# A change to a kernel

A Trainium2 kernel in raw Bass. Each change is traced through the code before it is run; then its result is given, and at the end why.

## The inputs

From the reference program:

~~~python
kernel_name = 'mk_vit_tower_d1_tok_img1024_r4_b172aa'
~~~

The reference program's inputs, by name, type and shape:

~~~text
x: float32 [8, 256, 256, 1]
L0_tok_Wa: float32 [1024, 1]
L0_tok_ba: float32 [1]
L0_tok_Wd1: float32 [3072, 3]
L0_tok_bd1: float32 [3]
L0_tok_Wd2: float32 [12288, 3]
L0_tok_bd2: float32 [3]
L0_tok_Wd3: float32 [49152, 3]
L0_tok_bd3: float32 [3]
L0_attn_A: float32 [64]
L0_attn_Wb: float32 [256, 64]
L0_attn_bb: float32 [64]
L0_attn_Wc: float32 [64, 256]
L0_attn_bc: float32 [256]
L0_attn_Wd: float32 [256, 256]
L0_attn_bd: float32 [256]
L0_attn_Wdelta: float32 [256, 64]
L0_attn_bdelta: float32 [64]
L0_ffn_clip_x: float32 [1]
L0_ffn_clip_down: float32 [1]
L0_ffn_w_gate: float32 [704, 256]
L0_ffn_w_up: float32 [704, 256]
L0_ffn_w_down: float32 [256, 704]
~~~

## The kernel

This version passes the check below. Parts that the changes do not touch are left out, as marked.

~~~python
from contextlib import ExitStack
import concourse.bass as bass
from concourse import mybir
def build_tower(nc, x, dot_weights, mixer_weights, channel_params, row_params, gate_rows, up_rows, down_rows, out):
    fp32, bf16, i16 = mybir.dt.float32, mybir.dt.bfloat16, mybir.dt.int16
    ALU, ACT, AX = mybir.AluOpType, mybir.ActivationFunctionType, mybir.AxisListType
    ABSMAX = bass.bass_isa.ReduceOp.absmax
    P = 128
    IMAGES, T, C, _ = x.shape
    HALVES = 2
    B = IMAGES // HALVES
    S = P // B
    R = T // S
    CH = C // P
    HID = P // 2
    INTER = down_rows.shape[2] - HID
    NT = INTER // P
    REST = INTER - NT * P
    TILES = NT + 1
    BLK = 512
    NBLK = HALVES * P * R // BLK
    TPB = BLK // P
    PAIR = B // 2 * T
    QMAX = 127.0
    EPS = 1e-5
    NW = 10
    A_, V_, H_, D_ = range(4)
    REF_ORDER = (H_, V_, D_)
    with ExitStack() as ctx:
        def sb(name, shape, dt=fp32):
            return ctx.enter_context(nc.sbuf_tensor(name, shape, dt))
        def sem(name):
            return ctx.enter_context(nc.semaphore(name))
        class Arena:
            def __init__(self, name, floats):
                self.tensor, self.floats, self.at = sb(name, [P, floats]), floats, 0
            def take(self, shape, dt=fp32, size=4):
# ... lines 38 to 47 left out
                sizes = dict(zip(names, shape[1:]))
                return v.rearrange(f"p ({' '.join(names)}) -> p {' '.join(names)}", **sizes) if len(names) > 1 else v
            def clear(self):
                self.at = 0
# ... lines 52 to 54 left out
        state_mem = Arena("state_mem", (7 * HALVES + 4 + 2 * HALVES) * PAIR)
# ... lines 56 to 136 left out
        diag = sb("diag", [P, CH, P])
        dn_row = sb("dn_row", [P, C])
        out_row = sb("out_row", [P, C])
        sig = sb("sig", [P, 3, 2])
        xmax = sb("xmax", [P, 3])
# ... lines 142 to 148 left out
        xq = state_mem.take([P, HALVES, R, C], bf16, 2)
        xqT = state_mem.take([P, NBLK, CH, BLK], bf16, 2)
        NU = NBLK * NT + NBLK // 2
        SIL, UPS = 5, 2
        silu = state_mem.take([P, SIL, BLK])
        early.clear()
        act = early.take([P, NU, BLK])
        amax = sb("amax", [P, NU // 2])
        amaxg = sb("amaxg", [P, NU // 2])
        amax1 = sb("amax1", [P, 1])
        ascale = sb("ascale", [P, 1])
        ainv = sb("ainv", [P, 1])
        raw.clear()
        act_i = raw.take([P, NU, BLK], i16, 2)
        up_s = raw.take([P, UPS, BLK])
        middle.clear()
        act_q = middle.take([P, NU, BLK], bf16, 2)
        WARM = (14, 20, 31, 6)
        NPAIR = HALVES * R // 2
        state_mem.clear()
        scaled = state_mem.take([P, 4, 2 * C])
        early.clear()
        res = early.take([P, NPAIR, 2 * C])
        bank = [ctx.enter_context(nc.psum_tensor(f"bank{n}", [P, 512], fp32)) for n in range(8)]
        OWN = [4, 0]
        def own(half, k):
            return bank[OWN[half] + k]
        def xq_bank(k, c):
            n = 6 + c if k == 0 else 6 + (k + 1) % 2
            at = 0 if k == 0 else c * BLK
            return bank[n][:, :].bitcast(bf16)[:, at:at + BLK]
        def down_bank(n, i):
            return bank[0 if (n, i) == (NPAIR - 1, 1) else n]
        x_in = [sem(f"x_in{n}") for n in range(3)]
        wT_in = sem("wT_in")
# ... lines 184 to 187 left out
        dve_seq, act_seq = sem("dve_seq"), sem("act_seq")
# ... lines 189 to 209 left out
        xqT_dve_ready, up_out, pool_act_ready = sem("xqT_dve_ready"), sem("up_out"), sem("pool_act_ready")
        acti_ready, actq_ready = sem("acti_ready"), sem("actq_ready")
        down_done, scaled_ready, res_ready = sem("down_done"), sem("scaled_ready"), sem("res_ready")
        dve_res_ready, stored = sem("dve_res_ready"), sem("stored")
        class Steps:
            def __init__(self, engine, semaphore):
                self.engine, self.semaphore, self.n = engine, semaphore, 0
            def mark(self, instruction):
                self.n += 1
                instruction.then_inc(self.semaphore, 1)
                return self.n
            def wait(self, n):
                self.engine.wait_ge(self.semaphore, n)
            def link(self, instruction):
                self.wait(self.mark(instruction))
        units = []
        for k in range(NBLK):
            units += [(t, k, None) for t in range(NT)]
            if k % 2:
                units.append((NT, k - 1, k))
        unit_of = {}
        for u, (t, k0, k1) in enumerate(units):
            unit_of[t, k0] = u
            if k1 is not None:
                unit_of[t, k1] = u
        UNITS_BY_BLOCK = [sum(1 for _, k0, k1 in units if max(k0, k1 or 0) <= k) for k in range(NBLK)]
        QUANT_ORDER, BLOCK_DONE = [], {}
        for k in range(NBLK):
            if k % 2 == 0:
                QUANT_ORDER.append(unit_of[NT, k])
            QUANT_ORDER += [unit_of[t, k] for t in range(NT)]
            BLOCK_DONE[k] = len(QUANT_ORDER)
        ROUND_ON_DVE = QUANT_ORDER[0:6:2] + QUANT_ORDER[6::3]
        POOL_PAIRS = (0, 1, 2, 3, 4)
        POOL_UNITS = (1, 3, 5, 7, 9, 11, 13, 15, 17, 19)
        def pool_units(n):
            return sum(1 for u in range(n) if u in POOL_UNITS)
        def dve_units(n):
            return n - pool_units(n)
        block = ctx.enter_context(nc.Block())
        @block.sync
        def _(sp_eng):
# ... lines 252 to 263 left out
            on_dve = 0
            for n in range(NPAIR):
                for cut in ((slice(0, 2 * C),) if n < NPAIR - 1 else (slice(0, C), slice(C, 2 * C))):
                    if n in POOL_PAIRS:
                        sp_eng.wait_ge(res_ready, POOL_PAIRS.index(n) + 1)
                    else:
                        on_dve += 1
                        sp_eng.wait_ge(dve_res_ready, on_dve)
                    sp_eng.dma_start(ov[n // (R // 2)][n % (R // 2)][:, cut], res[:, n, cut]).then_inc(stored, 16)
            sp_eng.wait_ge(stored, 16 * (NPAIR + 1))
        @block.gpsimd
        def _(pool):
            seq = Steps(pool, pool_seq)
            seq.mark(nc.gpsimd.memset(ident[:, :], 0.0))
            seq.link(nc.gpsimd.memset(ones[:, :], 1.0))
            nc.gpsimd.affine_select(out=ident[:, :], in_=ident[:, :], compare_op=ALU.not_equal, fill=1.0, base=0,
# ... lines 280 to 285 left out
            seq.link(nc.gpsimd.memset(strip_mask[:, :, :], 0.0))
            for level, (lo, hi) in enumerate(((0, 3), (3, 6), (6, NW))):
                for b in range(B):
                    step = seq.mark(nc.gpsimd.affine_select(
                        out=strip_mask[:, lo:hi, :], in_=strip_mask[:, lo:hi, :], compare_op=ALU.not_equal,
                        fill=0.5 ** (level + 1), base=-S * b, pattern=[[0, hi - lo], [-1, S]], channel_multiplier=1))
                    seq.wait(step)
            seq.mark(nc.gpsimd.memset(minus_half[:, :], -0.5))
            for k, scale in enumerate((0.25, 0.0625, 0.015625, 0.015625)):
                seq.mark(nc.gpsimd.memset(level_scale[:, k:k + 1], scale))
            seq.mark(nc.gpsimd.memset(ones3[:, :], 1.0))
            seq.link(nc.gpsimd.memset(restart[:, :], 1.0))
            seq.link(nc.gpsimd.memset(restart[:, 0:PAIR:T], 0.0))
# ... lines 299 to 312 left out
            for k in range(3):
                seq.link(nc.gpsimd.tensor_scalar(bsel[:, k, :], bpart[:, k, :], row_of3[:, k:k + 1], None, ALU.mult))
            seq.link(nc.gpsimd.tensor_tensor(bsel[:, 0, :], bsel[:, 0, :], bsel[:, 1, :], ALU.add))
            nc.gpsimd.tensor_tensor(bias3[:, :], bsel[:, 0, :], bsel[:, 2, :], ALU.add).then_inc(bias3_ready, 1)
            def inverse_std(n):
                norm, half = divmod(n, HALVES)
                pool.wait_ge(var_ready, n + 1)
                nc.gpsimd.tensor_tensor(rstd[:, norm, half, :], var[:, norm, half, :], minus_half[:, :],
                                        ALU.pow).then_inc(rstd_ready, 1)
# ... lines 322 to 324 left out
            nc.gpsimd.partition_all_reduce(gmax[:, :], xmax[:, :], P, ABSMAX).then_inc(gmax_ready, 1)
            for m, u in enumerate(POOL_UNITS):
                pool.wait_ge(silu_ready, u + 1)
                pool.wait_ge(up_out, m + 1)
                nc.gpsimd.tensor_tensor(act[:, u, :], up_s[:, m % UPS, :], silu[:, u % SIL, :],
                                        ALU.mult).then_inc(pool_act_ready, 1)
            pool.wait_ge(amax_ready, NU // 2)
            nc.gpsimd.partition_all_reduce(amaxg[:, :], amax[:, :], P, ABSMAX).then_inc(amaxg_ready, 1)
            for n in POOL_PAIRS:
# ... lines 334 to 339 left out
        def _(pe):
            def transpose(dst, src, eye):
                return nc.tensor.transpose(dst, src, eye)
            def keep_warm(count, into):
                for _ in range(count):
                    nc.tensor.matmul(into[:, :], ident16[:, :], restart[:, 0:PAIR // 2].bitcast(bf16), start=True, stop=True)
            def bands_transposed(half):
                pieces = [band[0][:, half, b, r * P:(r + 1) * P] for b in REF_ORDER for r in range(4)]
                pieces += [band[1][:, half, b, :] for b in REF_ORDER]
                pieces += [band[2][:, half, :, :].rearrange("p b n -> p (b n)")]
                for n, piece in enumerate(pieces):
                    if n == 0:
                        pe.wait_ge(bands[half], 1)
# ... lines 353 to 359 left out
            def dots(half):
                lg = own(half, 0)
                pe.wait_ge(wT_in, 16)
                for b in range(3):
                    pe.wait_ge(bT_ready[half], b + 1)
                    for r in range(4):
                        nc.tensor.matmul(lg[:, 0:3 * S], bandT[:, half, 4 * b + r, :],
                                         wT1[:, b, :, r::4], start=(b + r == 0), stop=(b == 2 and r == 3))
                pe.wait_ge(bT_ready[half], 4)
                for b in range(3):
# ... lines 370 to 373 left out
            def logits(half):
                if half == 0:
                    pe.wait_ge(rows_sem, 16)
                    pe.wait_ge(consts, 1)
                pe.wait_ge(part_ready, half + 1)
                lz = own(half, 0)[:, NW * S:NW * S + NW]
                nc.tensor.matmul(lz, same_image[:, :], part[:, half, :], start=True, stop=False)
                nc.tensor.matmul(lz, ones[0:1, :], bias10, start=False, stop=True).then_inc(logits_done, 1)
            def ffn_weights_transposed():
                for n in range(36):
# ... lines 384 to 390 left out
                    if kind < 2:
                        src = (wg_q, wu_q)[kind][:, t, c * P:(c + 1) * P]
                    else:
                        src = wdn_q[:, c, t * P:(t + 1) * P]
                    dst = own(0, n // 8 % 4)[:, :].bitcast(bf16)[:, (n % 8) * P:(n % 8 + 1) * P]
# ... lines 396 to 404 left out
            def xn_transposed(half, g):
                for c in range(CH):
                    for i in range(4):
                        r = 4 * g + i
                        if half == 1 and r >= R - 2:
                            pe.wait_ge(xn_late_ready, r - R + 3)
                        else:
                            pe.wait_ge(xn_ready, half * R + r + 1)
                        last = transpose(own(half, 2 * g + c)[:, i * P:(i + 1) * P],
                                         xn[:, half, r, c * P:(c + 1) * P], ident[:, :])
                    last.then_inc(xnT_psum, 1)
            def projections(half):
                if half == 0:
                    pe.wait_ge(mixer_in, 16)
                pe.wait_ge(xnT_ready, 4 * half + 4)
                for k, w in enumerate((wdel_t, wb_t)):
                    for pair in range(2):
                        for c in range(CH):
                            last = nc.tensor.matmul(own(half, k)[pair * HID:(pair + 1) * HID, :], w[:, c, :],
                                                    xnT[:, half, c, pair * PAIR:(pair + 1) * PAIR],
                                                    start=(c == 0), stop=(c == CH - 1))
                    last.then_inc(proj_done, 1)
            MIX = [2, 3, 0, 1]
            def mix_direct(half, banks):
                for n in banks:
                    if n == 2:
                        pe.wait_ge(relu_ready, half + 1)
                    if n == 3:
                        pe.wait_ge(bbar_ready, half + 1)
                    for i in range(2):
                        for c in range(CH):
                            nc.tensor.matmul(own(half, MIX[n])[:, i * C:(i + 1) * C], xnT[:, half, c, 2 * n + i::R],
                                             wd_t[:, c, :], start=(i == 0 and c == 0), stop=False,
                                             skip_group_check=True)
            def mix_state(half, banks):
# ... lines 440 to 451 left out
            def xq_transposed(k):
# ... lines 453 to 459 left out
                for c in range(CH):
                    dst = xq_bank(k, c)
                    for i in range(TPB):
                        half, r = divmod(k * TPB + i, R)
                        last = transpose(dst[:, i * P:(i + 1) * P],
                                         xq[:, half, r, c * P:(c + 1) * P], ident16[:, :])
                    if c == CH - 1 or k == 0:
                        last.then_inc(xqT_psum, 1)
            def gate_up(u):
# ... lines 469 to 474 left out
                for kind, done in ((0, gate_done), (1, up_done)):
                    if u >= 3:
                        if kind == 0:
                            pe.wait_ge(silu_ready, u - 2)
                        elif u - 3 in POOL_UNITS:
                            pe.wait_ge(up_out, pool_units(u - 2))
                        else:
                            pe.wait_ge(act_ready, dve_units(u - 2))
                    dst = bank[2 * (u % 3) + kind]
                    for n, k in enumerate((k0,) if k1 is None else (k0, k1)):
                        for c in range(CH):
                            w = wqT[:, 12 * kind + 2 * t + c, :]
                            if k1 is None:
                                last = nc.tensor.matmul(dst[:, :], w, xqT[:, k, c, :], start=(c == 0), stop=(c == CH - 1))
                            else:
                                last = nc.tensor.matmul(dst[n * REST:(n + 1) * REST, :], w[:, 0:REST],
                                                        xqT[:, k, c, :], start=(c == 0), stop=(c == CH - 1))
                    last.then_inc(done, 1)
            wdT = wqT[:, 24:36, :].rearrange("p (t c) n -> p t (c n)", c=CH)
            def down_tile(n, i, t, start, stop):
                k = 2 * n // TPB
                q = (2 * n + i) % TPB
                rows = slice(0, P) if t < NT else slice((k % 2) * REST, (k % 2 + 1) * REST)
                return nc.tensor.matmul(down_bank(n, i)[:, i * C:(i + 1) * C],
                                        act_q[rows, unit_of[t, k], q * P:(q + 1) * P], wdT[rows, t, :],
                                        start=start, stop=stop, skip_group_check=True)
            def down_first_block():
                for m, t in enumerate((NT, *range(NT))):
                    pe.wait_ge(actq_ready, m + 1)
                    for n in range(TPB // 2):
                        for i in range(2):
                            last = down_tile(n, i, t, start=(m == 0 and i == 0), stop=(m == NT))
                        if m == NT:
                            last.then_inc(down_done, 1)
            def down(n):
                pe.wait_ge(actq_ready, BLOCK_DONE[2 * n // TPB])
                for i in range(2):
                    if (n, i) == (NPAIR - 1, 1):
                        pe.wait_ge(scaled_ready, 1)
                    for t in range(TILES):
                        last = down_tile(n, i, t, start=(t == 0), stop=(t == NT))
                    if i == 1 or n == NPAIR - 1:
                        last.then_inc(down_done, 1)
            pe.wait_ge(ident_ready, 1)
            pe.wait_ge(x_in[0], 16)
# ... lines 520 to 545 left out
            xq_transposed(0)
            for k in range(NBLK):
                first = UNITS_BY_BLOCK[k - 1] if k else 0
                for u in range(first, UNITS_BY_BLOCK[k]):
                    if u == first + 2 and k + 1 < NBLK:
                        xq_transposed(k + 1)
                    gate_up(u)
            keep_warm(WARM[2], bank[7])
            down_first_block()
            for n in range(TPB // 2, NPAIR):
                down(n)
        @block.scalar
        def _(sc):
            seq = Steps(sc, act_seq)
            def coefficients():
                sc.wait_ge(col_in, 16)
                seq.mark(nc.scalar.activation(acol[:, 3:4], cols[:, 0:1], ACT.Relu))
                seq.link(nc.scalar.activation(acol[:, 0:1], cols[:, 0:1], ACT.Abs))
                seq.link(nc.scalar.activation(acol[:, 1:2], acol[:, 0:1], ACT.Exp, scale=-1.0))
                nc.scalar.activation(sig[:, 0, :], cols[:, 3:5], ACT.Exp, scale=-1.0).then_inc(clip_e, 1)
                nc.scalar.activation(acol[:, 2:3], acol[:, 1:2], ACT.Ln, bias=1.0).then_inc(acol_a, 1)
            def bands_out(half, groups):
                for g in groups:
                    sc.wait_ge(bT_psum[half], g + 1)
                    nc.scalar.activation(bandT[:, half, 4 * g:4 * g + 4, :].rearrange("p n q -> p (n q)"),
                                         own(half, g)[:, :], ACT.Copy).then_inc(bT_ready[half], 1)
            def softmax_exp(half):
                sc.wait_ge(z_ready, half + 1)
                nc.scalar.activation(ez[:, half, :], zc[:, half, :], ACT.Exp).then_inc(ez_ready, 1)
            def scale_vertical(half):
                sc.wait_ge(wts_ready, half + 1)
                for n in (2, 1, 0):
                    nc.scalar.activation(vband[n][:, half, :], band[n][:, half, V_, :], ACT.Copy,
                                         scale=wts[:, half, 3 * n + 1:3 * n + 2]).then_inc(v_ready, 1)
            def quantise_weights(kind):
                if kind == 0:
                    sc.wait_ge(winv_ready, 1)
                if kind < 2:
                    for t in range(TILES):
                        last = nc.scalar.activation((wg_i, wu_i)[kind][:, t, :], (wg_f, wu_f)[kind][:, t, :], ACT.Copy,
                                                    scale=winv[:, kind, t:t + 1])
                else:
                    for c in range(CH):
                        last = nc.scalar.activation(wdn_i[:, c, :], wdn_f[:, c, :], ACT.Copy, scale=winv[:, 2, c:c + 1])
                last.then_inc(wi_ready, 1)
            def ffn_weights_out(groups):
                for g in groups:
                    n = min(8, 36 - 8 * g)
                    sc.wait_ge(wqT_psum, g + 1)
                    nc.scalar.activation(wqT[:, 8 * g:8 * g + n, :].rearrange("p n q -> p (n q)"),
                                         own(0, g % 4)[:, :].bitcast(bf16)[:, 0:n * P], ACT.Copy).then_inc(wqT_ready, 1)
                if 4 in groups:
                    sc.wait_ge(dn_psum, 1)
                    nc.scalar.activation(dn_row[:, :], own(0, 1)[:, 0:C], ACT.Copy).then_inc(wqT_ready, 1)
            def normalise(norm, half, rows):
                sc.wait_ge(nmr_ready, norm * HALVES + half + 1)
                for r in rows:
                    nc.scalar.activation(xn[:, half, r, :], h[:, half, r, :], ACT.Identity,
                                         bias=nmr[:, norm, half, r:r + 1],
                                         scale=rstd[:, norm, half, r:r + 1]).then_inc(xn_ready, 1)
            def xn_out(half):
                for g in range(2):
                    for c in range(CH):
                        k = 2 * g + c
                        sc.wait_ge(xnT_psum, 4 * half + k + 1)
                        dst = xnT[:, half, c, :].rearrange("p (q r) -> p r q", r=R)[:, 4 * g:4 * g + 4, :]
                        nc.scalar.activation(dst, own(half, k)[:, :].rearrange("p (r q) -> p r q", r=4),
                                             ACT.Copy).then_inc(xnT_ready, 1)
            def softplus(half):
                sc.wait_ge(proj_done, 2 * half + 1)
                step = seq.mark(nc.scalar.activation(za[:, half, :], own(half, 0)[:, :], ACT.Abs, bias=cols[:, 2:3]))
                nc.scalar.activation(relu[:, half, :], own(half, 0)[:, :], ACT.Relu, bias=cols[:, 2:3]).then_inc(relu_ready, 1)
                seq.wait(step)
                seq.link(nc.scalar.activation(za[:, half, :], za[:, half, :], ACT.Exp, scale=-1.0))
                nc.scalar.activation(sp[:, half, :], za[:, half, :], ACT.Ln, bias=1.0).then_inc(sp_ready, 1)
            def decay_rate(half):
                sc.wait_ge(delta_ready, half + 1)
                if half == 0:
                    sc.wait_ge(acol_ready, 1)
                nc.scalar.activation(rate[:, :], delta[:, :], ACT.Copy, scale=acol[:, 4:5]).then_inc(rate_ready, 1)
            def decays(half):
                sc.wait_ge(alog_ready, half + 1)
                v = lambda t: t[:, half, :].rearrange("p (a t) -> p a t", t=T)
                nc.scalar.activation(v(edn)[:, :, 1:T], v(alog)[:, :, 0:T - 1], ACT.Exp, scale=-1.0).then_inc(edn_ready, 1)
                nc.scalar.activation(eup[:, half, :], alog[:, half, :], ACT.Exp).then_inc(eup_ready, 1)
# ... lines 631 to 658 left out
            def xq_out(k):
                sc.wait_ge(xqT_psum, k + 2)
                nc.scalar.activation(xqT[:, k, :, :].rearrange("p c t -> p (c t)"),
                                     bank[6 + (k + 1) % 2][:, :].bitcast(bf16), ACT.Copy).then_inc(xqT_ready, 1)
            sc.wait_ge(xinv_ready, 1)
            nc.scalar.activation(xq_i[:, 0, TPB:R, :], xn[:, 0, TPB:R, :], ACT.Copy, scale=xinv[:, :]).then_inc(xqi_ready, 1)
            sc.wait_ge(xqT_psum, 1)
            nc.scalar.activation(xqT[:, 0, 0, :], xq_bank(0, 0), ACT.Copy).then_inc(xqT_ready, 1)
            sc.wait_ge(gscale_ready, 1)
            for u, (t, k0, k1) in enumerate(units):
                if u - 2 in UNITS_BY_BLOCK[0:2]:
                    xq_out(2 + UNITS_BY_BLOCK.index(u - 2))
                sc.wait_ge(gate_done, u + 1)
                if u >= SIL:
                    if u - SIL in POOL_UNITS:
                        sc.wait_ge(pool_act_ready, pool_units(u - SIL + 1))
                    else:
                        sc.wait_ge(act_ready, dve_units(u - SIL + 1))
                nc.scalar.activation(silu[:, u % SIL, :], bank[2 * (u % 3)][:, :], ACT.Silu,
# ... lines 678 to 685 left out
            sc.wait_ge(ainv_ready, 1)
            for u in QUANT_ORDER:
                if u not in ROUND_ON_DVE:
                    nc.scalar.activation(act_i[:, u, :], act[:, u, :], ACT.Copy, scale=ainv[:, :]).then_inc(acti_ready, 1)
        @block.vector
        def _(dve):
            seq = Steps(dve, dve_seq)
            tt, ts, stt = nc.vector.tensor_tensor, nc.vector.tensor_scalar, nc.vector.scalar_tensor_tensor
            def analyse_level(n, half):
                rows, width = R >> n, C >> (n + 1)
                lh = lohi[n]
                if n == 0:
                    src = xt[:, half, :, :]
                    for q in range(2 if half == 0 else 1):
                        dve.wait_ge(x_in[q if half == 0 else 2], 16)
                        rr = slice(q * R // 2, (q + 1) * R // 2) if half == 0 else slice(0, R)
                        tt(lh[:, 0, rr, :], src[:, rr, 0::2], src[:, rr, 1::2], ALU.add)
                        step = seq.mark(tt(lh[:, 1, rr, :], src[:, rr, 0::2], src[:, rr, 1::2], ALU.subtract))
                else:
                    src = band[n - 1][:, half, A_, :].rearrange("p (r c) -> p r c", r=rows)
                    tt(lh[:, 0, :, :], src[:, :, 0::2], src[:, :, 1::2], ALU.add)
                    step = seq.mark(tt(lh[:, 1, :, :], src[:, :, 0::2], src[:, :, 1::2], ALU.subtract))
                seq.wait(step)
                dst = band[n][:, half, :, :].rearrange("p b (r c) -> p b r c", c=width)
                for op, lo in ((ALU.subtract, H_), (ALU.add, A_)):
# ... lines 711 to 714 left out
            def own_strips(half):
                if half == 0:
                    dve.wait_ge(consts, 1)
                    nc.vector.tensor_copy(ident16[:, :], ident[:, :])
                dve.wait_ge(dots_done, half + 1)
                seq.link(tt(picked[:, half, :, :].rearrange("p j s -> p (j s)"), own(half, 0)[:, 0:NW * S],
                            strip_mask[:, :, :].rearrange("p j s -> p (j s)"), ALU.mult))
                nc.vector.tensor_reduce(part[:, half, :], picked[:, half, :, :], AX.X, ALU.add).then_inc(part_ready, 1)
            def shifted_logits(half):
                dve.wait_ge(logits_done, half + 1)
                lz = own(half, 0)[:, NW * S:NW * S + NW]
                l9 = lz[:, 0:9].rearrange("p (l j) -> p l j", j=3)
                seq.mark(ts(zc[:, half, 9:10], lz[:, 9:10], -1.0, None, ALU.mult))
                seq.link(nc.vector.tensor_reduce(top[:, half, :], l9, AX.X, ALU.max))
                tt(zc[:, half, 0:9].rearrange("p (l j) -> p l j", j=3), l9,
                   top[:, half, :].unsqueeze(2).to_broadcast([P, 3, 3]), ALU.subtract).then_inc(z_ready, 1)
            def band_weights(half):
                dve.wait_ge(ez_ready, half + 1)
                e9 = ez[:, half, 0:9].rearrange("p (l j) -> p l j", j=3)
                seq.mark(ts(den[:, half, 3:4], ez[:, half, 9:10], 1.0, None, ALU.add))
                seq.link(nc.vector.tensor_reduce(den[:, half, 0:3], e9, AX.X, ALU.add))
                seq.link(nc.vector.reciprocal(rden[:, half, :], den[:, half, :]))
                seq.link(tt(rscl[:, half, :], rden[:, half, :], level_scale[:, :], ALU.mult))
                tt(wts[:, half, :].rearrange("p (l j) -> p l j", j=3), e9,
                   rscl[:, half, 0:3].unsqueeze(2).to_broadcast([P, 3, 3]), ALU.mult).then_inc(wts_ready, 1)
                dve.wait_ge(wts_ready, half + 1)
                seq.mark(ts(avg3[:, half, :], band[2][:, half, A_, :], rscl[:, half, 3:4], None, ALU.mult))
                seq.link(ts(wneg[:, half, :], wts[:, half, :], -1.0, None, ALU.mult))
            def synthesise_level(n, half):
                width = C >> (n + 1)
                bandv = band[n][:, half, :, :].rearrange("p b (r c) -> p b r c", c=width)
                avg = rec[n + 1] if n < 2 else avg3[:, half, :].unsqueeze(1)
                dst = syn[n]
                vert = vband[n][:, half, :].rearrange("p (r c) -> p r c", c=width)
                for odd, w in enumerate((wts, wneg)):
                    stt(dst[:, 0, odd::2, :], bandv[:, H_, :, :], w[:, half, 3 * n:3 * n + 1], avg, ALU.mult, ALU.add)
                dve.wait_ge(v_ready, 3 * half + 3 - n)
                for odd, w in enumerate((wts, wneg)):
                    step = seq.mark(stt(dst[:, 1, odd::2, :], bandv[:, D_, :, :], w[:, half, 3 * n + 2:3 * n + 3], vert,
                                        ALU.mult, ALU.add))
                seq.wait(step)
                full = rec[n] if n else h[:, half, :, :]
                tt(full[:, :, 0::2], dst[:, 0, :, :], dst[:, 1, :, :], ALU.add)
                seq.link(tt(full[:, :, 1::2], dst[:, 0, :, :], dst[:, 1, :, :], ALU.subtract))
            def moments(norm, half, n):
                return seq.mark(nc.vector.bn_stats(stats[:, norm, half, 2 * n:2 * n + 2, :].rearrange("p r k -> p (r k)"),
                                                   h[:, half, 2 * n:2 * n + 2, :].rearrange("p r c -> p c r")))
            def variances(norm, half, step):
                seq.wait(step)
                ts(var[:, norm, half, :], stats[:, norm, half, :, 2], 1.0 / C, EPS, ALU.mult, ALU.add).then_inc(var_ready, 1)
            def centre(norm, half):
                dve.wait_ge(rstd_ready, norm * HALVES + half + 1)
                stt(nmr[:, norm, half, :], stats[:, norm, half, :, 1], -1.0, rstd[:, norm, half, :],
                    ALU.mult, ALU.mult).then_inc(nmr_ready, 1)
            def normalise_rows(norm, rows):
                dve.wait_ge(nmr_ready, norm * HALVES + 2)
                for r in rows:
                    ts(xn[:, 1, r, :], h[:, 1, r, :], rstd[:, norm, 1, r:r + 1], nmr[:, norm, 1, r:r + 1], ALU.mult,
                       ALU.add).then_inc(xn_late_ready, 1)
            def small_coefficients():
                dve.wait_ge(acol_a, 1)
                seq.link(tt(acol[:, 4:5], acol[:, 2:3], acol[:, 3:4], ALU.add))
                ts(acol[:, 4:5], acol[:, 4:5], -1.0, None, ALU.mult).then_inc(acol_ready, 1)
                dve.wait_ge(clip_e, 1)
                seq.link(ts(sig[:, 1, :], sig[:, 0, :], 1.0, None, ALU.add))
                seq.link(nc.vector.reciprocal(sig[:, 2, :], sig[:, 1, :]))
                seq.link(ts(sig[:, 2, :], sig[:, 2, :], 1.0 / QMAX, None, ALU.mult))
            def weight_maxima(kind):
                if kind < 2:
                    dve.wait_ge((gate_in, up_in)[kind], 16)
                    src = (wg_f, wu_f)[kind][:, :, :]
                    dst = wabs[:, kind, :]
                else:
                    dve.wait_ge(down_in, 16)
                    src, dst = wdn_f[:, :, 0:INTER], wabs[:, 2, 0:CH]
                return seq.mark(nc.vector.tensor_reduce(dst, src, AX.X, ALU.max, apply_absolute_value=True))
            def weight_scales(step):
                seq.wait(step)
                for kind, n in ((0, TILES), (1, TILES), (2, CH)):
                    step = seq.mark(ts(wscale[:, kind, 0:n], wabs[:, kind, 0:n], 1.0 / QMAX, None, ALU.mult))
                seq.wait(step)
                for kind, n in ((0, TILES), (1, TILES), (2, CH)):
                    last = nc.vector.reciprocal(winv[:, kind, 0:n], wscale[:, kind, 0:n])
                last.then_inc(winv_ready, 1)
                for c in range(CH):
                    last = ts(diag[:, c, :], ident[:, :], wscale[:, 2, c:c + 1], None, ALU.mult)
                last.then_inc(diag_ready, 1)
            def clamp_weights(kind):
                dve.wait_ge(wi_ready, kind + 1)
                src, dst = ((wg_i, wg_q), (wu_i, wu_q), (wdn_i, wdn_q))[kind]
                ts(dst[:, :, :], src[:, :, :], QMAX, -QMAX - 1.0, ALU.min, ALU.max).then_inc(wq_ready, 1)
            def state_inputs(half):
                dve.wait_ge(sp_ready, half + 1)
                dve.wait_ge(relu_ready, half + 1)
                tt(delta[:, :], relu[:, half, :], sp[:, half, :], ALU.add).then_inc(delta_ready, 1)
                dve.wait_ge(delta_ready, half + 1)
                dve.wait_ge(proj_done, 2 * half + 2)
                stt(bbar[:, half, :], own(half, 1)[:, :], cols[:, 1:2], delta[:, :],
                    ALU.add, ALU.mult).then_inc(bbar_ready, 1)
                dve.wait_ge(rate_ready, half + 1)
                seq.link(nc.vector.tensor_tensor_scan(csum[:, :], restart[:, :], rate[:, :], 0.0,
                                                      ALU.mult, ALU.add))
                ts(alog[:, half, :], csum[:, :], -20.0, 20.0, ALU.max, ALU.min).then_inc(alog_ready, 1)
            def state(half):
                dve.wait_ge(edn_ready, half + 1)
                dve.wait_ge(bbar_ready, half + 1)
                seq.link(tt(bsh[:, :], bbar[:, half, :], edn[:, half, :], ALU.mult))
                seq.link(nc.vector.tensor_tensor_scan(hs[:, :], restart[:, :], bsh[:, :], 0.0,
                                                      ALU.mult, ALU.add))
                dve.wait_ge(eup_ready, half + 1)
                tt(hT[:, half, :], eup[:, half, :], hs[:, :], ALU.mult).then_inc(hT_ready, 1)
            def add_mix(half, pairs):
                for n in pairs:
                    dve.wait_ge(mix_done, half * R // 2 + n + 1)
                    rows = h[:, half, 2 * n:2 * n + 2, :].rearrange("p r c -> p (r c)")
                    tt(rows, own(half, (2, 3, 0, 1)[n])[:, :], rows, ALU.add).then_inc(mix_added, 1)
                    dve.wait_ge(mix_added, half * R // 2 + n + 1)
                    step = moments(1, half, n)
                return step
            def maximum(half, k, rows):
                return nc.vector.tensor_reduce(xmax[:, k:k + 1], xn[:, half, rows, :].rearrange("p r c -> p (r c)"), AX.X,
                                               ALU.max, apply_absolute_value=True)
            for n in range(3):
                analyse_level(n, 0)
            analyse_level(0, 1)
            own_strips(0)
            for n in (1, 2):
                analyse_level(n, 1)
            shifted_logits(0)
            band_weights(0)
            synthesise_level(2, 0)
            synthesise_level(1, 0)
            own_strips(1)
            synthesise_level(0, 0)
            shifted_logits(1)
            for n in range(R // 2):
                step = moments(0, 0, n)
            variances(0, 0, step)
            band_weights(1)
            synthesise_level(2, 1)
            synthesise_level(1, 1)
            centre(0, 0)
            synthesise_level(0, 1)
            for n in range(R // 2):
                step = moments(0, 1, n)
            variances(0, 1, step)
            small_coefficients()
            step = weight_maxima(0)
            centre(0, 1)
            normalise_rows(0, range(R - 2, R))
            state_inputs(0)
            weight_maxima(1)
            state(0)
            weight_scales(weight_maxima(2))
            state_inputs(1)
            clamp_weights(0)
            add_mix(0, (0, 1))
            state(1)
            step = add_mix(0, (2, 3))
            variances(1, 0, step)
            clamp_weights(1)
            clamp_weights(2)
            add_mix(1, (0, 1))
            centre(1, 0)
            step = add_mix(1, (2, 3))
            variances(1, 1, step)
            dve.wait_ge(xn_ready, (HALVES + 1) * R - 2)
            maximum(0, 0, slice(0, R)).then_inc(xmax_ready, 1)
            centre(1, 1)
            normalise_rows(1, range(R // 2, R))
            dve.wait_ge(xn_late_ready, 2 + R // 2)
            maximum(1, 1, slice(R // 2, R)).then_inc(xmax_ready, 1)
            dve.wait_ge(xn_ready, (HALVES + 1) * R - 2 + R // 2)
            maximum(1, 2, slice(0, R // 2)).then_inc(xmax_ready, 1)
            dve.wait_ge(gmax_ready, 1)
            seq.link(tt(gmax1[:, :], gmax[:, 0:1], gmax[:, 1:2], ALU.max))
            seq.link(stt(xscale[:, :], gmax1[:, :], gmax[:, 2:3], sig[:, 2, 0:1], ALU.max, ALU.mult))
            nc.vector.reciprocal(xinv[:, :], xscale[:, :]).then_inc(xinv_ready, 1)
            dve.wait_ge(xinv_ready, 1)
            def quantise_input(k):
                half, g = divmod(k, R // TPB)
                rows = slice(g * TPB, (g + 1) * TPB)
                if k == 1:
                    dve.wait_ge(xqi_ready, 1)
                else:
                    seq.link(ts(xq_i[:, half, rows, :], xn[:, half, rows, :], xinv[:, 0:1], None, ALU.mult))
                ts(xq[:, half, rows, :], xq_i[:, half, rows, :], QMAX, -QMAX - 1.0, ALU.min, ALU.max).then_inc(xq_ready, 1)
            quantise_input(0)
            ts(gscale[:, :, :], wscale[:, 0:2, :], xscale[:, 0:1], None, ALU.mult).then_inc(gscale_ready, 1)
            quantise_input(1)
            dve.wait_ge(xqT_psum, 2)
            nc.vector.tensor_copy(xqT[:, 0, 1, :], xq_bank(0, 1)).then_inc(xqT_dve_ready, 1)
            dve.wait_ge(gscale_ready, 1)
            quantise_input(2)
            def pair_maximum(m):
                dve.wait_ge(act_ready, dve_units(2 * m + 2))
                if pool_units(2 * m + 2):
                    dve.wait_ge(pool_act_ready, pool_units(2 * m + 2))
                nc.vector.tensor_reduce(amax[:, m:m + 1], act[:, 2 * m:2 * m + 2, :].rearrange("p a t -> p (a t)"),
                                        AX.X, ALU.max, apply_absolute_value=True).then_inc(amax_ready, 1)
            for u, (t, k0, k1) in enumerate(units):
                if u not in POOL_UNITS:
                    dve.wait_ge(silu_ready, u + 1)
                    dve.wait_ge(up_done, u + 1)
                    stt(act[:, u, :], bank[2 * (u % 3) + 1][:, :], gscale[:, 1, t:t + 1], silu[:, u % SIL, :],
                        ALU.mult, ALU.mult).then_inc(act_ready, 1)
                if u == 0:
                    quantise_input(3)
                    dve.wait_ge(xqT_psum, 3)
                    nc.vector.tensor_copy(xqT[:, 1, :, :].rearrange("p c t -> p (c t)"),
                                          bank[6][:, :].bitcast(bf16)).then_inc(xqT_dve_ready, 1)
                if u % 2 == 0 and u >= 4:
                    pair_maximum(u // 2 - 2)
            for m in (NU // 2 - 2, NU // 2 - 1):
                pair_maximum(m)
            dve.wait_ge(amaxg_ready, 1)
            seq.link(nc.vector.tensor_reduce(amax1[:, :], amaxg[:, :], AX.X, ALU.max))
            seq.link(tt(ascale[:, :], amax1[:, :], sig[:, 2, 1:2], ALU.mult))
            nc.vector.reciprocal(ainv[:, :], ascale[:, :]).then_inc(ainv_ready, 1)
            dve.wait_ge(ainv_ready, 1)
            def clamp(u):
                ts(act_q[:, u, :], act_i[:, u, :], QMAX, -QMAX - 1.0, ALU.min, ALU.max).then_inc(actq_ready, 1)
            rounded, on_act, clamped = {}, 0, 0
            for m, u in enumerate(QUANT_ORDER + [None]):
                if u in ROUND_ON_DVE:
                    rounded[u] = seq.mark(ts(act_i[:, u, :], act[:, u, :], ainv[:, 0:1], None, ALU.mult))
                if m:
                    v = QUANT_ORDER[m - 1]
                    if v in rounded:
                        seq.wait(rounded[v])
                    else:
                        on_act += 1
                        dve.wait_ge(acti_ready, on_act)
                    clamp(v)
            seq.link(ts(out_row[:, :], dn_row[:, :], ascale[:, 0:1], None, ALU.mult))
            def residual(n, first, tiles):
                half, g = divmod(n, R // 2)
                cut = slice(first * C, (first + tiles) * C)
                rows = h[:, half, 2 * g:2 * g + 2, :].rearrange("p r c -> p (r c)")[:, cut]
                step = tt(scaled[:, n % 4, cut].rearrange("p (i c) -> p i c", i=tiles),
                          down_bank(n, first)[:, cut].rearrange("p (i c) -> p i c", i=tiles),
                          out_row[:, :].unsqueeze(1).to_broadcast([P, tiles, C]), ALU.mult)
                if n in POOL_PAIRS:
                    step.then_inc(scaled_ready, 1)
                else:
                    seq.link(step)
                    step = tt(res[:, n, cut], scaled[:, n % 4, cut], rows, ALU.add)
                    step.then_inc(dve_res_ready, 1)
            for n in range(NPAIR):
                dve.wait_ge(down_done, n + 1)
                if n >= 4 and n - 4 in POOL_PAIRS:
                    dve.wait_ge(res_ready, POOL_PAIRS.index(n - 4) + 1)
                if n < NPAIR - 1:
                    residual(n, 0, 2)
            residual(NPAIR - 1, 0, 1)
            dve.wait_ge(down_done, NPAIR + 1)
            residual(NPAIR - 1, 1, 1)
def laid_out(i):
    import numpy as np
    P, C, HID = 128, 256, 64
    w3, w2, w1 = (np.asarray(i[f"L0_tok_Wd{k}"]) for k in (3, 2, 1))
    level1 = w3.reshape(3, P, P, 3).transpose(2, 0, 3, 1).reshape(P, -1)
    level2 = w2.reshape(3, 32, P, 3).transpose(2, 0, 3, 1).reshape(P, -1)
    level3 = np.zeros((4, 32, 4, 32), np.float32)
    level3[0, :, 3, :] = np.asarray(i["L0_tok_Wa"]).reshape(32, 32).T
    for k, band in enumerate((2, 1, 3)):
        level3[band, :, 0:3, :] = w1.reshape(3, 32, 32, 3)[k].transpose(1, 2, 0)
    dot_weights = np.concatenate([level1, level2, level3.reshape(P, -1)], 1)
    def by_channel(w):
        return np.asarray(w).reshape(2, P, -1).transpose(1, 0, 2).reshape(P, -1)
    mixer_weights = np.concatenate([by_channel(i["L0_attn_Wdelta"]), by_channel(i["L0_attn_Wb"]),
                                    by_channel(i["L0_attn_Wd"]), np.tile(np.asarray(i["L0_attn_Wc"]), (2, 1))], 1)
    per_channel = [np.tile(np.asarray(i[n]), P // len(i[n]))
                   for n in ("L0_attn_A", "L0_attn_bb", "L0_attn_bdelta", "L0_ffn_clip_x", "L0_ffn_clip_down")]
    rows = [np.asarray(i[n]) for n in ("L0_attn_bc", "L0_attn_bd", "L0_tok_bd3", "L0_tok_bd2", "L0_tok_bd1", "L0_tok_ba")]
    def by_tile(w):
        w = np.asarray(w)
        return np.concatenate([w, w[-HID:]]).reshape(-1, P, C).transpose(1, 0, 2)
    down = np.asarray(i["L0_ffn_w_down"])
    down = np.concatenate([down, down[:, -HID:]], 1).reshape(2, P, -1).transpose(1, 0, 2)
    return {"x": np.asarray(i["x"]), "dot_weights": dot_weights, "mixer_weights": mixer_weights,
            "channel_params": np.stack(per_channel, 1), "row_params": np.tile(np.concatenate(rows), (3, 1)),
            "gate_rows": by_tile(i["L0_ffn_w_gate"]), "up_rows": by_tile(i["L0_ffn_w_up"]), "down_rows": down}
def kernel(**inputs):
    import numpy as np
    import concourse.bacc as bacc
    from concourse.bass_utils import run_bass_kernel_spmd
    nc = bacc.Bacc("TRN2", target_bir_lowering=False, num_devices=1)
    arrays, args = {}, []
    for name, a in laid_out(inputs).items():
        a = np.ascontiguousarray(a)
        arrays[f"in_{name}"] = a
        args.append(nc.dram_tensor(f"in_{name}", a.shape, mybir.dt.from_np(a.dtype), kind="ExternalInput").ap())
    shape = inputs["x"].shape[:3]
    args.append(nc.dram_tensor("out", shape, mybir.dt.float32, kind="ExternalOutput").ap())
    build_tower(nc, *args)
    return run_bass_kernel_spmd(nc, [arrays], core_ids=[0]).results[0]["out"]
~~~

## The check

Each version is built for the chip and then run in the instruction-level simulator with its race detector on. The run must end, and the outputs must be finite and agree with the reference within bounds. A version can fail by a data race, a semaphore race, a deadlock, NaN or inf, wrong values, a read of memory that it has not written, or a refusal by the build. The simulator fills memory that was never written with NaN and refuses most reads of bytes that still belong to an earlier tile. The race detector takes semaphore waits and drains, with what follows from them, as order. Queue order serves between TensorE's matmuls and transposes, except in the row-tile case below; on another engine it does not order a compute instruction's write after an earlier compute instruction's read, whatever the distance. It also counts as data races, when nothing orders them, two engines on one PSUM bank and 32-partition quadrant, reads included; two matmuls from different row tiles of one tiling mode into one bank and quadrant; and two Pool instructions in which different Q7 cores both read or both write the same 16 partitions, the cores being counted from each operand's start partition. A wait on an engine's compute instruction covers its earlier compute instructions. Most reads of SBUF or PSUM bytes last written under another tensor's name are refused, padding included.

## Change 1, to the kernel above

~~~diff
--- before.py
+++ after.py
@@ -923,10 +923,9 @@
                     dve.wait_ge(xqT_psum, 3)
                     nc.vector.tensor_copy(xqT[:, 1, :, :].rearrange("p c t -> p (c t)"),
                                           bank[6][:, :].bitcast(bf16)).then_inc(xqT_dve_ready, 1)
-                if u % 2 == 0 and u >= 4:
-                    pair_maximum(u // 2 - 2)
-            for m in (NU // 2 - 2, NU // 2 - 1):
-                pair_maximum(m)
+                if u % 2 and u >= 3:
+                    pair_maximum(u // 2 - 1)
+            pair_maximum(NU // 2 - 1)
             dve.wait_ge(amaxg_ready, 1)
             seq.link(nc.vector.tensor_reduce(amax1[:, :], amaxg[:, :], AX.X, ALU.max))
             seq.link(tt(ascale[:, :], amax1[:, :], sig[:, 2, 1:2], ALU.mult))
@@ -934,19 +933,6 @@
             dve.wait_ge(ainv_ready, 1)
             def clamp(u):
                 ts(act_q[:, u, :], act_i[:, u, :], QMAX, -QMAX - 1.0, ALU.min, ALU.max).then_inc(actq_ready, 1)
-            rounded, on_act, clamped = {}, 0, 0
-            for m, u in enumerate(QUANT_ORDER + [None]):
-                if u in ROUND_ON_DVE:
-                    rounded[u] = seq.mark(ts(act_i[:, u, :], act[:, u, :], ainv[:, 0:1], None, ALU.mult))
-                if m:
-                    v = QUANT_ORDER[m - 1]
-                    if v in rounded:
-                        seq.wait(rounded[v])
-                    else:
-                        on_act += 1
-                        dve.wait_ge(acti_ready, on_act)
-                    clamp(v)
-            seq.link(ts(out_row[:, :], dn_row[:, :], ascale[:, 0:1], None, ALU.mult))
             def residual(n, first, tiles):
                 half, g = divmod(n, R // 2)
                 cut = slice(first * C, (first + tiles) * C)
@@ -960,12 +946,31 @@
                     seq.link(step)
                     step = tt(res[:, n, cut], scaled[:, n % 4, cut], rows, ALU.add)
                     step.then_inc(dve_res_ready, 1)
-            for n in range(NPAIR):
+            def scaled_pair(n):
                 dve.wait_ge(down_done, n + 1)
                 if n >= 4 and n - 4 in POOL_PAIRS:
                     dve.wait_ge(res_ready, POOL_PAIRS.index(n - 4) + 1)
-                if n < NPAIR - 1:
-                    residual(n, 0, 2)
+                residual(n, 0, 2)
+            rounded, on_act = {}, 0
+            for m, u in enumerate(QUANT_ORDER + [None]):
+                if u in ROUND_ON_DVE:
+                    rounded[u] = seq.mark(ts(act_i[:, u, :], act[:, u, :], ainv[:, 0:1], None, ALU.mult))
+                if m:
+                    v = QUANT_ORDER[m - 1]
+                    if v in rounded:
+                        seq.wait(rounded[v])
+                    else:
+                        on_act += 1
+                        dve.wait_ge(acti_ready, on_act)
+                    clamp(v)
+                    if m == BLOCK_DONE[0]:
+                        seq.link(ts(out_row[:, :], dn_row[:, :], ascale[:, 0:1], None, ALU.mult))
+                    for n in range(TPB // 2):
+                        if m == BLOCK_DONE[NBLK - 2] + 2 * n:
+                            scaled_pair(n)
+            for n in range(TPB // 2, NPAIR - 1):
+                scaled_pair(n)
+            dve.wait_ge(down_done, NPAIR)
             residual(NPAIR - 1, 0, 1)
             dve.wait_ge(down_done, NPAIR + 1)
             residual(NPAIR - 1, 1, 1)
~~~

### Trace

1. The diff, hunk by hunk.
 - Unit loop: `pair_maximum` moves from even u >= 4 (m = u//2-2) to odd u >= 3 (m = u//2-1), with one trailing call. It touches `act`, `amax`, `act_ready`, `pool_act_ready`, `amax_ready`.
 - The quantising loop and the `out_row` product are taken out of their old place.
 - The final loop becomes `scaled_pair(n)`: waits on `down_done` and `res_ready`, then `residual(n, 0, 2)`. It touches `scaled`, `res`, banks 0 to 7, `scaled_ready`, `dve_res_ready`.
 - The quantising loop returns with `out_row` at m == BLOCK_DONE[0] and pairs 0 and 1 inside it. Pairs 2 to 6 follow, then a bare `dve.wait_ge(down_done, NPAIR)` before the two halves of the last pair.

2. Constants. C = 256 gives CH = 2. `xn_transposed` covers 4 rows in each of 2 groups, so R = 8. NBLK = 2*128*8/512 = 4, TPB = 4, NPAIR = 8. The 36 transposed weight tiles give TILES = 6, NT = 5, REST = 64. NU = 4*5 + 2 = 22. Units: block 0 is 0-4, block 1 is 5-10, block 2 is 11-15, block 3 is 16-21. QUANT_ORDER = 10, 0, 1, 2, 3, 4, 5, 6, 7, 8, 9, 21, 11, ..., 20, and BLOCK_DONE = 6, 11, 17, 22.

3. Count of maxima. Odd u from 3 to 21 gives m = 0 to 9, and the trailing call gives m = 10. That is 11 increments, which meets Pool's `pool.wait_ge(amax_ready, NU // 2)` = 11. Every column of `amax` is written once.

4. Does the earlier maximum deadlock? At u = 3, DVE has issued units 0 and 2. `pair_maximum(0)` waits `act_ready` 1 and `pool_act_ready` 1, so Pool unit 1 must finish. Pool needs `silu_ready` 2 and `up_out` 1. ACT reaches silu of unit 6 with unit 2's product done (`u >= SIL` waits on u-5). PE reaches `gate_up(5)` with unit 2 consumed. At u = 11, m = 4: units 8 and 9, with DVE through unit 10; again Pool needs only unit 9. At u = 21, m = 9 needs Pool unit 19, whose gate and up need units at most 16. The ACT lines that signal `up_out` are left out; a delay of a few units there still fits these limits. No cycle appears in the printed lines.

5. Do the maxima read finished data? `pair_maximum(m)` waits `dve_units(2m+2)` and `pool_units(2m+2)`. For m = 10 that is 12 and 10. Both producers are covered before the reduce.

6. `out_row` at m = 6 reads `dn_row`, written by ACT in `ffn_weights_out`. Is it ordered? At m = 2 the value v = 0 is not in ROUND_ON_DVE, so `dve.wait_ge(acti_ready, on_act)` has already run. That wait covers ACT's earlier instructions, the `dn_row` copy among them. `ascale` was linked. `seq.link` ends the write before any later reader.

7. Pairs 0 and 1 inside the loop. The m tests are 17 and 19, with BLOCK_DONE[NBLK-2] = 17. By m = 17 DVE has issued 17 clamps, and `down_first_block` needs only `actq_ready` 6. PE therefore reaches `down_done` 1 and 2 without further DVE work. The remaining clamps come after a wait that is always met.

8. Does Pool's `res` write hit live `act`? `res` is [P, 8, 512] from the start of `early`, and `act` is [P, 22, 512] from the same start. So `res[:, n]` lies on `act` unit n. Pairs 0 and 1 land on units 0 and 1. Unit 0 is rounded on ACT (its `acti_ready` is waited at m = 2). Unit 1 is rounded on DVE (`seq.wait(rounded[v])` at m = 3). DVE raises `scaled_ready` after both, and Pool starts from that count. Rounding still pending at m = 17 reads units 16 to 20, which are other bytes.

9. PSUM. At m = 17 DVE reads bank 0 after `down_done` 1, and PE by then writes bank 1 or higher. Bank 0 is written again only for (7, 1), behind `pe.wait_ge(scaled_ready, 1)`. At m = 19 bank 1 is read after `down_done` 2. No shared bank here.

10. `scaled` overlays `xq_i` (both 2048 floats from the start of `state_mem`). The last reader of `xq_i` is DVE's clamp into `xq`, which PE's transposes wait for and which `down_done` so covers.

11. Slot reuse of `scaled`, four slots by n % 4. Pool consumes pairs 0 to 4 (its add's lines are left out; the `scaled_ready`/`res_ready` handshake shows it). New waits: n = 4 waits `res_ready` 1 before slot 0; n = 5 waits 2 before slot 1; n = 6 waits 3 before slot 2. What about n = 7? The old loop ran to n = 7 and there executed `dve.wait_ge(res_ready, POOL_PAIRS.index(n - 4) + 1)`, with n - 4 = 3, giving `res_ready` 4; only the residual was skipped by `if n < NPAIR - 1`. The new code replaces that trip with `dve.wait_ge(down_done, NPAIR)` alone.

12. Following it: `residual(7, 0, 1)` writes `scaled[:, 3, 0:C]`, and `residual(7, 1, 1)` writes `scaled[:, 3, C:2C]`. Pool's pair 3 reads slot 3. DVE's last knowledge of Pool is `res_ready` 3, meaning pairs 0 to 2. Could `down_done` 8 or 9 bring more? PE's `down` waits only on `actq_ready` and `scaled_ready` 1, both raised by DVE, so nothing of Pool's pair 3 passes through PE. `seq.link` on pairs 5 and 6 concerns DVE alone. The Pool read of slot 3 and the DVE write of slot 3 are unordered. The Trainium skill's big-picture page calls unsynced concurrent access to the same memory by two engines a real hazard.

13. Remaining counts: `down_done` reaches 9 and is waited at 9; `dve_res_ready` rises for n = 5, 6 and twice for 7, which matches the sync engine's four waits. No stall.

14. Weighing: the moved maxima and the early pairs hold on their waits. The one fault is the lost `res_ready` 4 before slot 3 of `scaled` is rewritten. It is a missing order on every schedule, which the detector counts even if Pool happens to finish first. The forecast is a data race in SBUF between Pool's read for pair 3 and DVE's write for pair 7.

Verdict before the run: it fails with a data race (chance of passing: 4 in 100).

### Result

The version failed with a data race.

~~~text
RaceCondition: Single-core race (core 0)
WRITE(state_mem) without proper synchronization with prior op READ(state_mem) which is Pool instruction #71, but this WRITE is only synchronized with Pool instructions through #70.
Prior Instruction I-234 :  PL TensorTensor wait:S[scaled_ready]>=4 out=[dt.float32@early_set+1536:[[14208, 128], [1, 512]]] in=[dt.float32@state_mem_set+1536:[[11264, 128], [1, 512]], dt.float32@h0_set+1536:[[4096, 128], [1, 512]]] op=AluOpType.add  update:S[res_ready]++1
Current Instruction I-1659 : DVE TensorTensor wait:S[down_done]>=8 out=[dt.float32@state_mem_set+1536:[[11264, 128], [1, 256]]] in=[dt.float32@bank7_set:[[512, 128], [1, 256]], dt.float32@out_row_set:[[256, 128], [1, 256]]] op=AluOpType.mult  update:S[dve_seq]++1
~~~

## Trying a fix

Steps 11 and 12 found this fault. Pool instruction #71, waiting `scaled_ready` >= 4, is pair 3's add on slot 3; DVE I-1659, waiting only `down_done` >= 8, is `residual(7, 0, 1)` and is synchronized through #70, pair 2. The bare wait must be joined by `res_ready` 4.

~~~diff
--- before.py
+++ after.py
@@ -972,4 +972,5 @@
                 scaled_pair(n)
             dve.wait_ge(down_done, NPAIR)
+            dve.wait_ge(res_ready, POOL_PAIRS.index(NPAIR - 5) + 1)
             residual(NPAIR - 1, 0, 1)
             dve.wait_ge(down_done, NPAIR + 1)
~~~

`POOL_PAIRS.index(3) + 1` is 4, so Pool's add for pair 3 ends before either half of pair 7 writes slot 3 of `scaled`. Pool needs only `scaled_ready` 4 for that add, which DVE raised earlier, so no cycle arises and no count changes. The remaining risk is a second fault that the first one hid, among the early pairs or moved maxima; their printed waits hold. Chance of passing: 92 in 100.

The patched version passed the check.

The run confirms the repair under the checker and shows no second fault behind it; the patched version was not run on a chip. The patch cures the fault by restoring the wait on Pool's use of the slot before pair 7. It gives up only the overlap of that unsafe write with Pool's add, and keeps the moved maxima and early pairs. No other printed reuse of `scaled` lacks its wait.

## Why change 1 failed

The deciding rule comes from the check: a later write on one engine must be ordered after another engine's earlier read of the same bytes, by semaphore waits or drains or by what follows from them. Before the change the old loop's trip for n = 7 made that wait, because only the residual stood under `if n < NPAIR - 1`. A chip is exposed too: the Trainium skill's big-picture page says engines run in parallel unless a semaphore orders them, so a late Pool could read pair 7's products. Not run there.

The trace in hindsight. Steps 11 and 12 decided it and named the reported pair.
Step 4 gives a wrong reason for "ACT reaches silu of unit 6 with unit 2's product done": 6 - 5 = 1, a Pool unit, so ACT waits for `pool_act_ready` 1; unit 7 waits for unit 2. The conclusion survives.
Step 10 puts `xq_i` at the start of `state_mem`: its `take` is among the lines left out. Step 4 on `up_out` and step 11 on Pool's adds also leaned on left-out lines; the message confirms the latter for pair 3. The patched version keeps the moved maxima and early pairs, and its pass settles under the checker that they neither hang nor race.

To carry over. When a trip of a loop is peeled off, list every wait which that trip ran, those outside a condition included. Check that each write of the peeled code is still ordered after the last reader of the buffer slot that it reuses, by that wait or by another.
